# A change to a kernel

A Trainium2 kernel in raw Bass. Each change is traced through the code before it is run; then its result is given, and at the end why.

## The inputs

The reference program's inputs, by name, type and shape:

~~~text
L0_attn_y: float32 [8, 1024, 256]
L0_attn_Wq: float32 [1024, 256]
L0_attn_bq: float32 [1024]
L0_attn_Wk: float32 [1024, 256]
L0_attn_bk: float32 [1024]
L0_attn_Wv: float32 [1024, 256]
L0_attn_bv: float32 [1024]
L0_attn_Wo: float32 [256, 1024]
L0_attn_bo: float32 [256]
L0_ffn_router_w: float32 [64, 256]
L0_ffn_w_gate: float32 [64, 256, 192]
L0_ffn_w_up: float32 [64, 256, 192]
L0_ffn_w_down: float32 [64, 192, 256]
L0_ffn_ws_gate_up: float32 [256, 384]
L0_ffn_ws_down: float32 [192, 256]
~~~

## The kernel

This version passes the check below. Parts that the changes do not touch are left out, as marked.

~~~python
from contextlib import ExitStack
import concourse.bass as bass
from concourse import mybir
F32 = mybir.dt.float32
F32R = mybir.dt.float32r
BF16 = mybir.dt.bfloat16
U32 = mybir.dt.uint32
ALU = mybir.AluOpType
ACT = mybir.ActivationFunctionType
AX = mybir.AxisListType.X
P = 128
B, N, D = 8, 1024, 256
T = B * N
H, DK = 16, 64
# ... lines 15 to 17 left out
E, TOPK, F, C = 64, 8, 192, 128
F2 = F - P
KD = D // P
TILES = T // P
KT = N // P
# ... lines 23 to 25 left out
HALF = 512
UNIT = 4
UNITS = TILES // UNIT
HIGH, LOW = 0, 1
DMA = 16
def alone(engine, met, *waits):
    waits = [(sem, v if isinstance(v, int) else engine.to_reg(v)) for sem, v in waits]
    engine.wait_ge(*met)
    for sem, value in waits:
        engine.wait_ge(sem, value)
def known(v, least):
    return isinstance(v, int) and v < least
def f32(ap):
    return ap.bitcast(F32)
def norm_stage(nc, ctx, io, keep):
    def sb(name, shape, dt=F32):
        return ctx.enter_context(nc.sbuf_tensor(name, shape, dt))
# ... lines 43 to 48 stand in the diff
    x_in = sb("x_in", [P, 2, UNIT, D])
    normed = sb("normed", [P, 2, UNIT, D])
    xt32 = sb("xt32", [P, 2, KD, HALF])
    xt_high = sb("xt_high", [P, 2, KD, HALF], F32R)
    xt_low = sb("xt_low", [P, 2, KD, HALF], F32R)
# ... lines 54 to 73 left out
    top = sb("top", [P, UNIT, TOPK])
# ... lines 75 to 88 left out
    w_stored = sem("w_stored")
# ... lines 90 to 93 left out
    x_loaded = sem("x_loaded")
# ... lines 95 to 102 left out
    logits_ready = sem("logits_ready")
# ... lines 104 to 109 left out
    mask_kept = sem("mask_kept")
# ... lines 111 to 116 left out
    xt_stored = sem("xt_stored")
    weight_stored = sem("weight_stored")
    v_stored = sem("v_stored")
# ... lines 120 to 125 stand in the diff
    block = ctx.enter_context(nc.Block())
    @block.sync
    def _(sp):
# ... lines 129 to 185 left out
        sp.dma_start(io["rows"][T:T + C, :], zeros[:]).then_inc(pads_stored, DMA)
        sp.dma_start(io["moe"][T:T + C, :], zeros[:, 0:D]).then_inc(pads_stored, DMA)
        unit(0, 1, True)
        store_weights(2)
        with sp.Fori(1, UNITS // 2 - 1) as i:
# ... lines 191 to 198 stand in the diff
        sp.wait_ge(weight_stored, DMA * UNITS)
        sp.wait_ge(v_stored, DMA * UNIT * UNITS)
        sp.wait_ge(shared_stored, DMA * UNITS)
    @block.gpsimd
    def _(pool):
        nc.gpsimd.memset(zeros[:], 0.0).then_inc(zeros_set, 1)
        nc.gpsimd.memset(minus_half[:], -0.5).then_inc(ready, 1)
        nc.gpsimd.memset(ident[:], 0.0).then_inc(ready, 1)
        pool.wait_ge(ready, 2)
        nc.gpsimd.affine_select(out=ident[:], in_=ident[:], compare_op=ALU.not_equal, fill=1.0, base=0,
                                pattern=[[-1, P]], channel_multiplier=1).then_inc(ready, 1)
        def power(v):
            pool.wait_ge(var_ready, v + 1)
            nc.gpsimd.tensor_tensor(rstd0[:], var_eps[:], minus_half[:], ALU.pow).then_inc(pow_ready, 1)
        def low_part(v, par):
            pool.wait_ge(xt_highs, v + 1)
            if not known(v, 2):
                pool.wait_ge(xt_stored, DMA * 4 * (v - 1))
            for k in range(KD):
                last = nc.gpsimd.tensor_tensor(xt_low[:, par, k, :], xt32[:, par, k, :], f32(xt_high[:, par, k, :]),
                                               ALU.subtract)
            last.then_inc(xt_lows, 1)
        def unit(i, par, more):
            u = i * 2 + par
            pool.wait_ge(chosen_ready, u + 1)
            nc.gpsimd.tensor_copy(masks[:, bass.ds(u * UNIT, UNIT), :], chosen[:]).then_inc(mask_kept, 1)
# ... lines 225 to 234 stand in the diff
        unit(UNITS // 2 - 1, 0, True)
        unit(UNITS // 2 - 1, 1, False)
    @block.scalar
    def _(act):
        def weight_high(n):
            act.wait_ge(wv_in, DMA * (n + 1))
            if n == 2:
                act.wait_ge(w_stored, DMA * 4)
            nc.scalar.copy((wv if n == 0 else wqk)[:, HIGH], wv32[:]).then_inc(w_high, 1)
# ... lines 244 to 256 left out
        def unit(i, par, more, weights=None):
# ... lines 258 to 306 left out
    def _(dve):
        NORM_LINKS, VEC = 7, 20
# ... lines 309 to 313 left out
            def link(ins, standing=False):
                count[0] += 1
                ins.then_inc(vec, 1)
                if standing:
                    alone(dve, (x_loaded, DMA), (vec, start + count[0]))
                else:
                    dve.wait_ge(vec, start + count[0])
# ... lines 321 to 405 left out
    def _(pe):
# ... lines 407 to 480 left out
        with pe.Fori(1, UNITS // 2 - 1) as i:
            unit(i, 0, True)
# ... lines 483 to 587 stand in the diff
SCORES = 4 * KT
SHUFFLES = 12
QUADS = 4 * SLOTS
ITEMS = ({2: "PJ", 3: "MT", 5: "XT"}, {2: "PJ", 4: "GU"}, {2: "PJ", 3: "MT"}, {2: "PJ", 5: "DN"})
HAS_ITEM = {"PJ": 3, "XT": 1, "GU": 1, "DN": 1}
FILLERS = (((), (), ("RECIP10", "RECIP11")),
           (("RECIP12", "RECIP13"), ("OUT1",), ("TOKEN0", "TOKEN1", "TOKEN2")),
# ... lines 595 to 602 stand in the diff
assert (LOOP1 - LOOP0) % 2 == 0
def run_steps(engine, step):
    for s, flags in HEAD:
# ... lines 606 to 611 left out
def present(name, g, flags):
    fin, att, nxt, prj = flags
# ... lines 614 to 620 left out
SUM_PLACE = (25, 8)
def ring_before(s, place, fin):
    if place < RING:
        last = max(m for m in range(SCORES + 2) if m % RING == place)
        return "score", SCORES * (s - 1) + last - 2 + 1
    before = place - RING
# ... lines 627 to 633 left out
def one(ap, i, pattern, out):
    return ap[bass.ds(i, 1)].rearrange(f"o {pattern} -> {out}", p=P)
# ... lines 636 to 639 left out
def load_tokens(sp, io, keep, p, half):
    if known(p, 1) or not known(p, FIRST_RELOAD):
        cols = slice(half * HALF, (half + 1) * HALF)
        sp.dma_start(f32(keep["x_t"][:, :, :, cols]), one(io["xt"][:, :, :, :, cols], p // PAIRS, "p a k c", "(o p) a k c")
                     ).then_inc(keep["x_loaded"][half], DMA)
def load_weights_of(sp, io, keep, p, par):
    hp = p % PAIRS
    sp.dma_start(f32(keep["w_qk"][:, par]), one(io["wqk"], hp, "p w a k c", "(o p) w a k c")
                 ).then_inc(keep["w_loaded"], DMA)
    sp.dma_start(keep["bias"][:, par, :], one(io["bqk"], hp, "p w", "(o p) w")).then_inc(keep["w_loaded"], DMA)
def attention_stage(nc, ctx, io, keep):
    def sb(name, shape, dt=F32):
        return ctx.enter_context(nc.sbuf_tensor(name, shape, dt))
    def sem(name):
        return ctx.enter_context(nc.semaphore(name))
    psum, ident = keep["psum"], keep["ident"]
# ... lines 656 to 661 stand in the diff
    k_rest = sb("k_rest", [DK + 1, 2, 2, N], F32R)
    high = sb("high", [P, 2, 2, N], F32R)
# ... lines 664 to 671 stand in the diff
    merged = sb("merged", [P, P + 2 * GROUP])
    minus_max = sb("minus_max", [2 * GROUP, 2, P], F32R)
    w_gu = sb("w_gu", [P, 2, KD, 2 * F])
    w_d0 = sb("w_d0", [P, 2, D])
    w_d1 = sb("w_d1", [P, 2, D])
    count_slot = sb("count_slot", [P, 1], U32)
    count_rows = sb("count_rows", [P, P])
# ... lines 679 to 687 left out
    set_up = sem("set_up")
    ones_row = sem("ones_row")
    standing = sem("standing")
    x_loaded, w_loaded = keep["x_loaded"], keep["w_loaded"]
    v_loaded = sem("v_loaded")
    pj_filled = sem("pj_filled")
    highs_ready = sem("highs_ready")
    lows_ready = sem("lows_ready")
    placed = sem("placed")
    quad_filled = sem("quad_filled")
    quad_reduced = sem("quad_reduced")
    turn_filled = (sem("turn_filled0"), sem("turn_filled1"))
    shift_ready = (sem("shift_ready0"), sem("shift_ready1"))
# ... lines 701 to 719 left out
    experts_loaded = sem("experts_loaded")
    slot_copied = sem("slot_copied")
    counts_loaded = sem("counts_loaded")
    tokens_vec = sem("tokens_vec")
# ... lines 724 to 733 stand in the diff
                pe.wait_ge(*((probs_ready, at_most(count, SCORES * NP)) if kind == "score" else (sum_copied, count)))
        def score(s, par, fin, g, i, h):
            half, kt, j = g // 2, GROUP * (g % 2) + i, 8 * g + 2 * i + h
            place = ring_place(g, j)
            out = ring[place % RING]
            ring_free(s, place, fin)
            if j == 0:
                if known(s, 1):
                    pe.wait_ge(ones_row, 1)
                pe.wait_ge(placed, DMA * SHUFFLES * (s + 1))
            keys = slice(kt * P, (kt + 1) * P)
            cols = slice(half * HALF, (half + 1) * HALF)
# ... lines 746 to 776 left out
        def pv(p, par, gg):
# ... lines 778 to 782 left out
            for i in range(GROUP):
                kt = GROUP * (gg % 2) + i
                for h in range(2):
                    rows = slice(DK * h, DK * (h + 1))
# ... lines 787 to 789 left out
        def add_up(s, half, fin):
            place = SUM_PLACE[half]
            ring_free(s, place, fin)
            pe.wait_ge(sums_added, 14 * s if half else 14 * s + 7)
            for h in range(2):
                last = nc.tensor.matmul(ring[place % RING][DK * h:DK * (h + 1), :], ones[:], sums[:, half, h, :],
                                        start=True, stop=True)
            last.then_inc(sum_filled, 1)
        def item(s, par, flags, g, name):
            fin, att, nxt, prj = flags
# ... lines 800 to 806 stand in the diff
                if nxt and not known(reduced - 1, 1):
                    pe.wait_ge(quad_reduced, reduced - 1)
                if which == 0:
# ... lines 810 to 821 stand in the diff
                nc.tensor.transpose(work[:, 2, 0:P], merged[:, 2 * GROUP * half:2 * GROUP * half + P], ident[:]).then_inc(turn_filled[half], 1)
            elif name == "XT":
                pe.wait_ge(quad_reduced, at_most(reduced - 1, QUADS * NP))
                pe.wait_ge(tokens_loaded, DMA * (s + 1))
                for kd in range(KD):
                    last = nc.tensor.transpose(work[:, 1, kd * P:(kd + 1) * P], x_e[:, par, kd * P:(kd + 1) * P], ident[:])
                last.then_inc(xt_filled, 1)
            elif name == "GU":
                pe.wait_ge(quad_reduced, at_most(reduced - 1, QUADS * NP))
                pe.wait_ge(xt_copied, s + 1)
                pe.wait_ge(experts_loaded, 3 * DMA * (s + 1))
                for c in range(3):
                    for kd in range(KD):
                        last = nc.tensor.matmul(work[:, 1, c * P:(c + 1) * P], w_gu[:, par, kd, c * P:(c + 1) * P],
                                                x_et[:, kd, :], start=(kd == 0), stop=(kd == KD - 1))
                last.then_inc(gu_filled, 1)
            elif name == "DN":
                pe.wait_ge(quad_reduced, at_most(reduced - 1, QUADS * NP))
                pe.wait_ge(hidden_ready, s + 1)
# ... lines 841 to 846 stand in the diff
                for n in range(2 * GROUP):
                    if att:
# ... lines 849 to 853 left out
                if g == 0 and fin:
                    add_up(s, 1, fin)
                    pv(s - 1, 1 - par, SLOTS - 1)
                if g == 2 and att:
                    add_up(s, 0, fin)
                if g > 0 and att:
# ... lines 860 to 865 stand in the diff
        def item(s, par, g, name):
            if name == "PJ":
                which, half = g % 2, g // 2
                if g == 0 and not known(s, 0):
                    act.wait_ge(placed, DMA * SHUFFLES * (s + 1))
                act.wait_ge(pj_filled, 4 * (s + 2) + g + 1)
                nc.scalar.activation(high[:, par, which, half * HALF:(half + 1) * HALF], work[:, 0, :],
                                     ACT.Identity, bias=bias[:, par, which:which + 1]).then_inc(highs_ready, 1)
# ... lines 874 to 876 left out
            elif name == "GU":
# ... lines 878 to 881 left out
                nc.scalar.copy(up_gate[:], work[:, 1, 0:3 * P])
                nc.scalar.copy(up_rest[:], work[F2:P, 1, 2 * P:3 * P]).then_inc(gate_ready, 1)
            elif name == "DN":
                act.wait_ge(dn_filled, s + 1)
                if not known(s, 2):
# ... lines 887 to 892 stand in the diff
            if h == 0:
                if i == 0 and not known(4 * s + g - 1, 1):
# ... lines 895 to 900 left out
        def empty(p, half):
# ... lines 902 to 904 left out
            nc.scalar.copy(sum_all[:, half, :], ring[SUM_PLACE[half] % RING]).then_inc(sum_copied, 1)
        def step(s, par, flags):
            fin, att, nxt, prj = flags
            for g in range(SLOTS):
# ... lines 909 to 912 left out
                        item(s, par, g, ITEMS[g][n])
                if g == 0 and fin:
# ... lines 915 to 920 stand in the diff
        nc.vector.memset(ones[:], 1.0).then_inc(set_up, 1)
# ... lines 922 to 927 stand in the diff
                col = 2 * GROUP * (q // GROUP) + GROUP * h + q % GROUP
# ... lines 929 to 946 stand in the diff
                half, n = int(name[-2]), int(name[-1])
                if not (fin if half else att):
# ... lines 949 to 952 left out
                cols = slice(n * P, (n + 1) * P)
                nc.vector.reciprocal(sum_all[:, half, cols], sum_all[:, half, cols]).then_inc(recip_ready, 1)
# ... lines 955 to 978 left out
                    nc.vector.tensor_scalar(count_rows[:], count_rows[:], keep["rank"][:, bass.ds(e, 1)], None,
                                            ALU.is_le).then_inc(tokens_vec, 1)
# ... lines 981 to 988 left out
                    nc.vector.tensor_scalar(token[:, 1 - par:2 - par], n_before[:], keep["valid"][:, bass.ds(e, 1)],
                                            keep["first"][:, bass.ds(e, 1)], ALU.mult, ALU.add
                                            ).then_inc(tokens_ready, 1)
        def step(s, par, flags):
            fin, att, nxt, prj = flags
            for g in range(SLOTS):
# ... lines 995 to 1004 left out
                if prj:
                    low_part(s, par, g)
                for name in FILLERS[g][1]:
                    filler(s, par, flags, name)
                if nxt:
# ... lines 1010 to 1015 stand in the diff
        nc.gpsimd.memset(count_rows[:], 0.0).then_inc(standing, 1)
# ... lines 1017 to 1032 stand in the diff
                        pool.wait_ge(silu_vec, 3 * s + 3)
                        nc.gpsimd.tensor_tensor(silu[:], up_gate[:, P:3 * P], silu[:], ALU.mult).then_inc(gated, 1)
                        pool.wait_ge(gated, s + 1)
                        nc.gpsimd.tensor_tensor(hidden[:, 0:P], up_gate[:, 0:P], silu[:, 0:P], ALU.mult)
                        nc.gpsimd.tensor_tensor(hidden[0:F2, P:2 * P], up_rest[:], silu[0:F2, P:2 * P], ALU.mult
                                                ).then_inc(hidden_ready, 1)
                    pool.wait_ge(probs_ready, SCORES * s + 16 * half + 2 * kt + 2)
                    if kt == 1:
                        if not known(s, 1):
                            pool.wait_ge(sum_copied, 2 * s + half - 1)
                        first = probs[:, 0, :, :]
                    else:
                        first = sums[:, half, :, :]
# ... lines 1046 to 1053 left out
            if att:
# ... lines 1055 to 1057 left out
                alone(pool, (standing, 1), *waits)
                nc.gpsimd.indirect_dma_start(
                    out=io["moe"], out_offset=bass.IndirectOffsetOnAxis(ap=token[:, par:par + 1], axis=0),
                    in_=y_e[:, par, :], in_offset=None, compute_op=ALU.add).then_inc(scattered, DMA)
        def fetch(s, par):
            alone(pool, (standing, 1), (tokens_ready, s + 2))
            nc.gpsimd.indirect_dma_start(
# ... lines 1065 to 1070 stand in the diff
    def _(sp):
        def shift_out(p, par, half):
            if known(p, 1):
                sp.wait_ge(shift_ready[half], p + 1)
            else:
                alone(sp, (standing, 1), (shift_placed[half], DMA * p), (shift_ready[half], p + 1))
            sp.dma_start(f32(q_rest[DK:DK + 1, par, half, :, :]), f32(minus_max[:, half, :])
                         ).then_inc(shift_placed[half], DMA)
        def store(p, half):
            if known(p, 1):
                sp.wait_ge(out_ready, 2 * p + half + 1)
            else:
# ... lines 1083 to 1088 stand in the diff
            p, pp = s + 1, 1 - par
            if nxt:
                waits = [(lows_ready, 4 * (s + 2))]
                if not known(s, 0):
                    waits.append((placed, DMA * SHUFFLES * (s + 1)))
# ... lines 1094 to 1108 stand in the diff
                waits = []
                if not known(s, 0):
                    waits.append((experts_loaded, 3 * DMA * (s + 1)))
# ... lines 1112 to 1124 stand in the diff
                    waits.append((v_loaded, DMA * (s + 1)))
# ... lines 1126 to 1132 stand in the diff
                load_weights_of(sp, io, keep, s + 3, pp)
                load_tokens(sp, io, keep, s + 3, 0)
            if fin:
                store(s - 1, 1)
            if nxt:
                shift_out(s + 1, pp, 0)
            if att:
                store(s, 0)
            if loads:
# ... lines 1142 to 1147 stand in the diff
def output_stage(nc, ctx, io, keep):
    def sb(name, shape, dt=F32):
        return ctx.enter_context(nc.sbuf_tensor(name, shape, dt))
    def sem(name):
        return ctx.enter_context(nc.semaphore(name))
    psum, ident = keep["psum"], keep["ident"]
# ... lines 1154 to 1180 left out
    block = ctx.enter_context(nc.Block())
# ... lines 1182 to 1193 left out
    def _(sp):
        def unit(i, par):
            u = i * 2 + par
            waits = [(ot_loaded[0], DMA * u), (ot_loaded[1], DMA * u), (xm_loaded, 2 * DMA * u)] if not known(u, 1) else []
            if not known(u, 2):
                waits += [(ot_low, 2 * (u - 1)), (rest_ready, u - 1)]
            if waits:
                alone(sp, (loaded_w, DMA), *waits)
            for n in range(2):
                sp.dma_start(ot32[:, par, n * BATCH:(n + 1) * BATCH],
                             io["ot"][bass.ds(i * PAIRS + n * BATCH, BATCH), :, par * HALF:(par + 1) * HALF]
                             .rearrange("h p c -> p h c")).then_inc(ot_loaded[n], DMA)
            if known(u, 1):
                sp.dma_start(bv[:], io["bv"]).then_inc(loaded_b, DMA)
                sp.dma_start(bo[:], io["bo"]).then_inc(loaded_b, DMA)
            sp.dma_start(x_in[:, par], x_v[bass.ds(u, 1)].rearrange(parts)).then_inc(xm_loaded, DMA)
            sp.dma_start(moe[:, par], moe_v[bass.ds(u, 1)].rearrange(parts)).then_inc(xm_loaded, DMA)
        rounds(sp, unit)
    @block.gpsimd
    def _(pool):
        def unit(i, par):
            u = i * 2 + par
            pool.wait_ge(xm_loaded, 2 * DMA * (u + 1))
            if not known(u, 2):
                pool.wait_ge(y_ready, 2 * (u - 1))
            nc.gpsimd.tensor_tensor(rest[:, par], x_in[:, par], moe[:, par], ALU.add).then_inc(rest_ready, 1)
        rounds(pool, unit)
# ... lines 1221 to 1342 left out
def build(nc, io):
    def dram(name, shape):
        return nc.dram_tensor(name, shape, F32, kind="Internal").ap()
# ... lines 1346 to 1352 left out
    with ExitStack() as ctx:
        keep = {
            "psum": ctx.enter_context(nc.psum_tensor("psum", [P, 8, HALF], F32)),
            "ident": ctx.enter_context(nc.sbuf_tensor("ident", [P, P], F32)),
        }
        for name in ("rank", "valid", "first"):
            keep[name] = ctx.enter_context(nc.sbuf_tensor(name, [P, E], F32))
        keep["x_t"] = ctx.enter_context(nc.sbuf_tensor("x_t", [P, 2, KD, N], F32R))
        keep["w_qk"] = ctx.enter_context(nc.sbuf_tensor("w_qk", [P, 2, 2, 2, KD, P], F32R))
        keep["bias"] = ctx.enter_context(nc.sbuf_tensor("bias", [P, 2, 2], F32))
        keep["wo32"] = ctx.enter_context(nc.sbuf_tensor("wo32", [P, PAIRS, D], F32))
        keep["loaded_w"] = ctx.enter_context(nc.semaphore("loaded_w"))
        keep["x_loaded"] = tuple(ctx.enter_context(nc.semaphore(f"xt_loaded{n}")) for n in range(2))
# ... lines 1366 to 1376 stand in the diff
            output_stage(nc, sub, io, keep)
def kernel(**inputs):
# ... lines 1379 to 1394 left out
    io, feed = {}, {}
    for name, v in arrays.items():
        v = np.ascontiguousarray(v)
        feed[f"in_{name}"] = v
        io[name] = nc.dram_tensor(f"in_{name}", v.shape, F32, kind="ExternalInput").ap()
    io["out"] = nc.dram_tensor("out_y", (T, D), F32, kind="ExternalOutput").ap()
# ... lines 1401 to 1403 left out
~~~

## The check

Each version is built for the chip and then run in the instruction-level simulator with its race detector on. The run must end, and the outputs must be finite and agree with the reference within bounds. A version can fail by a data race, a semaphore race, a deadlock, NaN or inf, wrong values, a read of memory that it has not written, or a refusal by the build. The simulator fills memory that was never written with NaN and refuses most reads of bytes that still belong to an earlier tile.

## Change 1, to the kernel above

~~~diff
--- before.py
+++ after.py
@@ -43,6 +43,8 @@
     def sem(name):
         return ctx.enter_context(nc.semaphore(name))
     psum, ident, masks = keep["psum"], keep["ident"], keep["masks"]
+    upto, steps, reach = keep["upto"], keep["steps"], keep["reach"]
+    slot_f, pad_row, expert_i = keep["slot_f"], keep["pad_row"], keep["expert_i"]
     transposed_ps = psum[:, 0:2, :]
     router_ps = psum[:, 2, 0:UNIT * E]
     gate_ps, up_ps, down_ps = psum[:, 3, :], psum[:, 4, :], psum[:, 5, :]
@@ -120,6 +122,7 @@
     shared_stored = sem("shared_stored")
     pads_stored = sem("pads_stored")
     rest_zero = sem("rest_zero")
+    consts = sem("t_consts")
     x_v = io["x"].rearrange("(u t p) d -> u p t d", p=P, t=UNIT)
     rows_v = io["rows"][0:T, :].rearrange("(u t p) d -> u p t d", p=P, t=UNIT)
     moe_v = io["moe"][0:T, :].rearrange("(u t p) d -> u p t d", p=P, t=UNIT)
@@ -191,8 +194,12 @@
             unit(i, 0, True)
             unit(i, 1, True)
         unit(UNITS // 2 - 1, 0, False)
+        sp.wait_ge(w_stored, DMA * 8)
+        load_tokens(sp, io, keep, 0, 0)
+        load_tokens(sp, io, keep, 0, 1)
+        load_weights_of(sp, io, keep, 0, 0)
+        load_weights_of(sp, io, keep, 1, 1)
         unit(UNITS // 2 - 1, 1, False)
-        sp.wait_ge(w_stored, DMA * 8)
         sp.wait_ge(pads_stored, DMA * 2)
         sp.wait_ge(normed_stored, DMA * UNITS)
         sp.wait_ge(xt_stored, DMA * 4 * UNITS)
@@ -225,10 +232,27 @@
             if more:
                 power(u + 1)
                 low_part(u + 1, 1 - par)
+        def table_constants():
+            nc.gpsimd.memset(upto[:], 1.0).then_inc(consts, 1)
+            nc.gpsimd.memset(steps[:], 0.0).then_inc(consts, 1)
+            pool.wait_ge(consts, 2)
+            nc.gpsimd.affine_select(out=upto[:], in_=upto[:], compare_op=ALU.is_ge, fill=0.0, base=0,
+                                    pattern=[[1, P]], channel_multiplier=-1).then_inc(consts, 1)
+            nc.gpsimd.memset(steps[:, 0, TILES:P], 1.0).then_inc(consts, 1)
+            nc.gpsimd.memset(steps[:, 1, TILES:TILES + 1], 1.0).then_inc(consts, 1)
+            nc.gpsimd.iota(reach[:], pattern=[[1, P]], base=0, channel_multiplier=0,
+                           allow_small_or_imprecise_dtypes=True).then_inc(consts, 1)
+            nc.gpsimd.iota(slot_f[:], pattern=[[1, 1]], base=0, channel_multiplier=1,
+                           allow_small_or_imprecise_dtypes=True).then_inc(consts, 1)
+            nc.gpsimd.iota(pad_row[:], pattern=[[1, 1]], base=T, channel_multiplier=1,
+                           allow_small_or_imprecise_dtypes=True).then_inc(consts, 1)
+            nc.gpsimd.iota(expert_i[:], pattern=[[1, E]], base=0, channel_multiplier=0,
+                           allow_small_or_imprecise_dtypes=True).then_inc(consts, 1)
         power(0)
         low_part(0, 0)
         unit(0, 0, True)
         unit(0, 1, True)
+        table_constants()
         with pool.Fori(1, UNITS // 2 - 1) as i:
             unit(i, 0, True)
             unit(i, 1, True)
@@ -483,105 +507,13 @@
             unit(i, 1, True)
         unit(UNITS // 2 - 1, 0, True)
         unit(UNITS // 2 - 1, 1, False)
-def table_stage(nc, ctx, io, keep):
-    def sb(name, shape, dt=F32):
-        return ctx.enter_context(nc.sbuf_tensor(name, shape, dt))
-    def sem(name):
-        return ctx.enter_context(nc.semaphore(name))
-    psum, masks = keep["psum"], keep["masks"]
-    ones = sb("ones_bf", [P, P], BF16)
-    upto = sb("upto", [P, P], BF16)
-    slot_f = sb("slot_f", [P, 1])
-    pad_row = sb("pad_row", [P, 1])
-    expert_i = sb("expert_i", [P, E])
-    counts = sb("counts", [P, E, TILES])
-    carry = sb("carry", [P, E, TILES])
-    running = sb("running", [P, E, TILES])
-    before = sb("before", [P, E, TILES])
-    tile_of = sb("tile_of", [P, E])
-    base = sb("base", [P, E])
-    rows = sb("rows_sb", [P, TILES // 2, P])
-    scratch = sb("scratch_t", [P, E])
-    consts = sem("t_consts")
-    counted = sem("counted")
-    counts_out = sem("counts_out")
-    row_filled = sem("row_filled")
-    rows_out = sem("rows_out")
-    rows_stored = sem("rows_stored")
-    tvec = sem("tvec")
-    block = ctx.enter_context(nc.Block())
-    @block.gpsimd
-    def _(pool):
-        nc.gpsimd.memset(ones[:], 1.0).then_inc(consts, 1)
-        nc.gpsimd.memset(upto[:], 1.0).then_inc(consts, 1)
-        pool.wait_ge(consts, 2)
-        nc.gpsimd.affine_select(out=upto[:], in_=upto[:], compare_op=ALU.is_ge, fill=0.0, base=0,
-                                pattern=[[1, P]], channel_multiplier=-1).then_inc(consts, 1)
-        nc.gpsimd.iota(slot_f[:], pattern=[[1, 1]], base=0, channel_multiplier=1,
-                       allow_small_or_imprecise_dtypes=True).then_inc(consts, 1)
-        nc.gpsimd.iota(pad_row[:], pattern=[[1, 1]], base=T, channel_multiplier=1,
-                       allow_small_or_imprecise_dtypes=True).then_inc(consts, 1)
-        nc.gpsimd.iota(expert_i[:], pattern=[[1, E]], base=0, channel_multiplier=0,
-                       allow_small_or_imprecise_dtypes=True).then_inc(consts, 1)
-        nc.gpsimd.memset(carry[:], 1.0).then_inc(consts, 1)
-        pool.wait_ge(consts, 7)
-        nc.gpsimd.memset(carry[:, :, 0:1], 0.0).then_inc(consts, 1)
-    @block.tensor
-    def _(pe):
-        pe.wait_ge(consts, 1)
-        flat = masks[:].rearrange("p j e -> p (j e)")
-        for n in range(8):
-            nc.tensor.matmul(psum[:, n, :], ones[:], flat[:, n * HALF:(n + 1) * HALF], start=True, stop=True
-                             ).then_inc(counted, 1)
-        pe.wait_ge(consts, 3)
-        for n in range(8):
-            pe.wait_ge(counts_out, n + 1)
-            for g in range(4):
-                j = 4 * n + g
-                last = nc.tensor.matmul(psum[:, n, g * P:(g + 1) * P], flat[:, j * P:(j + 1) * P], upto[:],
-                                        start=True, stop=True)
-            last.then_inc(row_filled, 1)
-    @block.scalar
-    def _(act):
-        for n in range(8):
-            act.wait_ge(counted, n + 1)
-            nc.scalar.copy(counts[:, :, 8 * n:8 * n + 8].rearrange("p e j -> p j e"),
-                           psum[:, n, :].rearrange("p (j e) -> p j e", e=E)).then_inc(counts_out, 1)
-        for n in range(8):
-            act.wait_ge(row_filled, n + 1)
-            nc.scalar.copy(rows[:, 4 * n:4 * n + 4, :], psum[:, n, :].rearrange("p (g q) -> p g q", q=P)
-                           ).then_inc(rows_out, 1)
-    @block.sync
-    def _(sp):
-        load_tokens(sp, io, keep, 0, 0)
-        load_tokens(sp, io, keep, 0, 1)
-        load_weights_of(sp, io, keep, 0, 0)
-        sp.wait_ge(rows_out, 8)
-        sp.dma_start(io["counts"].rearrange("(g r) q -> r g q", r=P), rows[:]).then_inc(rows_stored, DMA)
-        sp.wait_ge(rows_stored, DMA)
-    @block.vector
-    def _(dve):
-        count = [0]
-        def link(ins):
-            count[0] += 1
-            ins.then_inc(tvec, 1)
-            dve.wait_ge(tvec, count[0])
-        dve.wait_ge(consts, 8)
-        dve.wait_ge(counts_out, 8)
-        link(nc.vector.tensor_tensor_scan(running[:].rearrange("p e j -> p (e j)"),
-                                          carry[:].rearrange("p e j -> p (e j)"),
-                                          counts[:].rearrange("p e j -> p (e j)"), 0.0, ALU.mult, ALU.add))
-        link(nc.vector.tensor_scalar(before[:], running[:], slot_f[:, 0:1], None, ALU.is_le))
-        link(nc.vector.tensor_reduce(out=tile_of[:], in_=before[:], axis=AX, op=ALU.add))
-        link(nc.vector.tensor_tensor(before[:], before[:], counts[:], ALU.mult))
-        link(nc.vector.tensor_reduce(out=base[:], in_=before[:], axis=AX, op=ALU.add))
-        nc.vector.tensor_scalar(keep["rank"][:], base[:], -1.0, slot_f[:, 0:1], ALU.mult, ALU.add)
-        link(nc.vector.tensor_scalar(keep["valid"][:], tile_of[:], float(TILES), None, ALU.is_lt))
-        link(nc.vector.tensor_scalar(base[:], tile_of[:], float(P), pad_row[:, 0:1], ALU.mult, ALU.subtract))
-        link(nc.vector.tensor_tensor(base[:], base[:], keep["valid"][:], ALU.mult))
-        link(nc.vector.tensor_scalar(keep["first"][:], base[:], pad_row[:, 0:1], None, ALU.add))
-        link(nc.vector.tensor_scalar(scratch[:], tile_of[:], float(TILES - 1), float(E), ALU.min, ALU.mult))
-        link(nc.vector.tensor_tensor(keep["count_row"][:], scratch[:], expert_i[:], ALU.add))
+        pe.wait_ge(consts, 9)
+        pe.wait_ge(logits_ready, UNITS)
+        pe.wait_ge(mask_kept, UNITS)
+        for j in range(TILES):
+            for n in range(2):
+                nc.tensor.matmul(psum[n * TILES:(n + 1) * TILES, 2, 0:E], steps[:, n, TILES - j:2 * TILES - j],
+                                 masks[:, j, :], start=(j == 0), stop=(j == TILES - 1))
 SLOTS = 4
 GROUP = KT // 2
 RING = 3
@@ -595,8 +527,8 @@
            (("SILU0", "SILU1"), ("SILU2",), ("RECIP00", "RECIP01")),
            (("RECIP02", "RECIP03"), ("OUT0",), ()))
 FULL = (True, True, True, True)
-HEAD = [(-2, (False, False, False, True)), (-1, (False, False, True, True)), (0, (False, True, True, True)),
-        (1, FULL), (2, FULL)]
+SECOND = (2, 3, 1, 0)
+HEAD = [(0, (False, True, True, True)), (1, FULL), (2, FULL)]
 LOOP0, LOOP1 = 3, NP - 3
 TAIL = [(NP - 3, FULL), (NP - 2, (True, True, True, False)), (NP - 1, (True, True, False, False)),
         (NP, (True, False, False, False))]
@@ -656,6 +588,8 @@
     ring = [psum[:, b, :] for b in range(RING)]
     out_ps = psum[:, 3, :]
     work = psum[:, 4:8, :]
+    probs = sb("probs", [P, KT, 2, HALF])
+    sums = sb("sums", [P, 2, 2, HALF])
     q_full = sb("q_full", [P, 2, 2, N], F32R)
     q_rest = sb("q_rest", [DK + 1, 2, 2, 2, HALF], F32R)
     k_full = sb("k_full", [P, 2, 2, N], F32R)
@@ -664,8 +598,6 @@
     low = sb("low", [P, 2, 2, N], F32R)
     x_t, w_qk, bias = keep["x_t"], keep["w_qk"], keep["bias"]
     v_sb = sb("v_sb", [P, 2, KT, P])
-    probs = sb("probs", [P, KT, 2, HALF])
-    sums = sb("sums", [P, 2, 2, HALF])
     out_raw = sb("out_raw", [P, 2, HALF])
     sum_all = sb("sum_all", [P, 2, HALF])
     ones = sb("ones", [P, DK])
@@ -724,10 +656,23 @@
     tokens_ready = sem("tokens_ready")
     tokens_loaded = sem("tokens_loaded")
     scattered = sem("scattered")
+    masks, upto, reach = keep["masks"], keep["upto"], keep["reach"]
+    slot_f, pad_row, expert_i = keep["slot_f"], keep["pad_row"], keep["expert_i"]
+    running, has, earlier = keep["running"], keep["has"], keep["earlier"]
+    tile_of, base, scratch, rows = keep["tile_of"], keep["base"], keep["scratch"], keep["rows_sb"]
+    halves = [slice(0, TILES), slice(TILES, P)]
+    has_ones = sem("has_ones")
+    running_ready = sem("running_ready")
+    earlier_ready = sem("earlier_ready")
+    row_filled = sem("row_filled")
+    rows_out = sem("rows_out")
+    rows_stored = sem("rows_stored")
+    table_filled = sem("table_filled")
+    tvec = sem("tvec")
+    table_ready = sem("table_ready")
     block = ctx.enter_context(nc.Block())
     @block.tensor
     def _(pe):
-        pe.wait_ge(set_up, 4)
         def ring_free(s, place, fin):
             kind, count = ring_before(s, place, fin)
             if not known(count, 1):
@@ -800,7 +745,6 @@
             reduced = QUADS * (s + 1) + 4 * g
             if name == "PJ":
                 which, half = g % 2, g // 2
-                cols = slice(half * HALF, (half + 1) * HALF)
                 out = work[:, 0, :]
                 if known(s, 0) and 4 * (s + 2) + g > 0:
                     pe.wait_ge(lows_ready, 4 * (s + 2) + g)
@@ -810,12 +754,7 @@
                     pe.wait_ge(x_loaded[half], DMA * x_loads(s + 2))
                 if g == 0:
                     pe.wait_ge(w_loaded, 2 * DMA * (s + 3))
-                terms = [(HIGH, HIGH), (LOW, HIGH), (HIGH, LOW)]
-                for j, (wp, xp) in enumerate(terms):
-                    for kd in range(KD):
-                        last = nc.tensor.matmul(out, w_qk[:, par, which, wp, kd, :], x_t[:, xp, kd, cols],
-                                                start=(j == 0 and kd == 0), stop=(j == 2 and kd == KD - 1))
-                last.then_inc(pj_filled, 1)
+                product(out, par, which, half)
             elif name == "MT":
                 half = 0 if g == 2 else 1
                 pe.wait_ge(quad_reduced, reduced)
@@ -841,6 +780,82 @@
                 nc.tensor.matmul(work[:, 1, 0:D], hidden[:, 0:P], w_d0[:, par, :], start=True, stop=False)
                 nc.tensor.matmul(work[:, 1, 0:D], hidden[:, P:2 * P], w_d1[:, par, :], start=False, stop=True
                                  ).then_inc(dn_filled, 1)
+        def product(out, par, which, half):
+            cols = slice(half * HALF, (half + 1) * HALF)
+            terms = [(HIGH, HIGH), (LOW, HIGH), (HIGH, LOW)]
+            for j, (wp, xp) in enumerate(terms):
+                for kd in range(KD):
+                    last = nc.tensor.matmul(out, w_qk[:, par, which, wp, kd, :], x_t[:, xp, kd, cols],
+                                            start=(j == 0 and kd == 0), stop=(j == 2 and kd == KD - 1))
+            last.then_inc(pj_filled, 1)
+        def head():
+            def first_rows(n):
+                if n >= 3:
+                    pe.wait_ge(rows_out, n - 2)
+                for g in range(4):
+                    j = 4 * n + g
+                    last = nc.tensor.matmul(psum[:, 1 + n % 3, g * P:(g + 1) * P], flat[:, j * P:(j + 1) * P], upto[:],
+                                            start=True, stop=True)
+                last.then_inc(row_filled, 1)
+            def table(lo, hi):
+                pe.wait_ge(earlier_ready, 1)
+                for e in range(lo, hi):
+                    for n, part in enumerate(halves):
+                        last = nc.tensor.matmul(psum[:, n, 2 * e:2 * e + 2], earlier[part, e, :], has[part, :, e],
+                                                start=True, stop=True)
+                last.then_inc(table_filled, 1)
+            def first_quad(q):
+                for h in range(2):
+                    if q:
+                        pe.wait_ge(quad_reduced, 2 * (q - 1) + h + 1)
+                    for part in range(2):
+                        head_rows = slice(DK * h, DK * (h + 1))
+                        last = nc.tensor.matmul(work[:, 2 * h + part, :], high[head_rows, 0, 0, q * P:(q + 1) * P],
+                                                high[head_rows, 0, 1, part * HALF:(part + 1) * HALF],
+                                                start=True, stop=True)
+                    last.then_inc(quad_filled, 1)
+            def second_project(g):
+                if g == 1:
+                    pe.wait_ge(shift_ready[0], 1)
+                if g == 2:
+                    pe.wait_ge(table_ready, 1)
+                product(psum[:, SECOND[g], :], 1, g % 2, g // 2)
+            flat = masks[:].rearrange("p j e -> p (j e)")
+            pe.wait_ge(x_loaded[0], DMA)
+            pe.wait_ge(x_loaded[1], DMA)
+            pe.wait_ge(w_loaded, 2 * 2 * DMA)
+            for g in range(SLOTS):
+                if g == 2:
+                    pe.wait_ge(running_ready, 4)
+                product(psum[:, g, :], 0, g % 2, g // 2)
+            pe.wait_ge(highs_ready, 4)
+            first_quad(0)
+            pe.wait_ge(lows_ready, 4)
+            for n in range(3):
+                first_rows(n)
+            for n in range(3, 6):
+                first_rows(n)
+            first_quad(1)
+            for n in range(6, 8):
+                first_rows(n)
+            first_quad(2)
+            pe.wait_ge(rows_out, 7)
+            table(0, E // 4)
+            first_quad(3)
+            table(E // 4, E // 2)
+            pe.wait_ge(set_up, 4)
+            pe.wait_ge(rows_out, 8)
+            pe.wait_ge(quad_reduced, 2 * GROUP)
+            nc.tensor.transpose(psum[:, 3, 0:P], merged[:, 0:P], ident[:]).then_inc(turn_filled[0], 1)
+            first_quad(4)
+            second_project(0)
+            first_quad(5)
+            second_project(1)
+            first_quad(6)
+            second_project(2)
+            second_project(3)
+            first_quad(7)
+            pe.wait_ge(lows_ready, 8)
         def step(s, par, flags):
             fin, att, nxt, prj = flags
             for g in range(SLOTS):
@@ -860,6 +875,7 @@
                     pv(s, par, g - 1)
                 if nxt:
                     quad(s, par, flags, 2 * g + 1)
+        head()
         run_steps(pe, step)
     @block.scalar
     def _(act):
@@ -887,6 +903,26 @@
                     act.wait_ge(scattered, DMA * (s - 1))
                 nc.scalar.activation(y_e[:, par, :], work[:, 1, 0:D], ACT.Copy, scale=x_e[:, par, bass.ds(s + D, 1)]
                                      ).then_inc(y_weighted, 1)
+        def head():
+            act.wait_ge(has_ones, 1)
+            for n, part in enumerate(halves):
+                mine = slice(n * E // 2, (n + 1) * E // 2)
+                nc.scalar.copy(running[part, :], psum[halves[0], 2, mine]).then_inc(running_ready, 1)
+                nc.scalar.copy(has[part, 1, :], psum[halves[1], 2, mine]).then_inc(running_ready, 1)
+            def first_high(s, g, bank):
+                which, half = g % 2, g // 2
+                act.wait_ge(pj_filled, 4 * (s + 2) + g + 1)
+                nc.scalar.activation(high[:, s % 2, which, half * HALF:(half + 1) * HALF], bank,
+                                     ACT.Identity, bias=bias[:, s % 2, which:which + 1]).then_inc(highs_ready, 1)
+            for g in range(SLOTS):
+                first_high(-2, g, psum[:, g, :])
+            for n in range(8):
+                act.wait_ge(row_filled, n + 1)
+                nc.scalar.copy(rows[:, 4 * n:4 * n + 4, :], psum[:, 1 + n % 3, :].rearrange("p (g q) -> p g q", q=P)
+                               ).then_inc(rows_out, 1)
+            for g in range(SLOTS):
+                first_high(-1, g, psum[:, SECOND[g], :])
+            act.wait_ge(rows_stored, DMA * 4)
         def exp(s, g, i, h):
             kt, j = GROUP * (g % 2) + i, 8 * g + 2 * i + h
             act.wait_ge(scores_ready, SCORES * s + j + 1)
@@ -915,6 +951,7 @@
                     empty(s - 1, 1)
                 if g == 2 and att:
                     empty(s, 0)
+        head()
         run_steps(act, step)
     @block.vector
     def _(dve):
@@ -922,6 +959,7 @@
         nc.vector.memset(merged[:], 0.0).then_inc(set_up, 1)
         nc.vector.memset(hidden[:], 0.0).then_inc(set_up, 1)
         nc.vector.memset(w_d1[:], 0.0).then_inc(set_up, 1)
+        nc.vector.memset(has[:, 0, :], 1.0).then_inc(has_ones, 1)
         def reduce(s, q):
             for h in range(2):
                 dve.wait_ge(quad_filled, QUADS * (s + 1) + 2 * q + h + 1)
@@ -929,18 +967,22 @@
                 nc.vector.tensor_reduce(out=merged[:, col:col + 1],
                                         in_=work[:, 2 * h:2 * h + 2, :].rearrange("p b c -> p (b c)"),
                                         axis=AX, op=ALU.max, negate=True).then_inc(quad_reduced, 1)
-        def low_part(s, par, g):
+        def low_part(s, par, g, bank=None):
             which, half = g % 2, g // 2
+            if bank is None:
+                bank = work[:, 0, :]
             cols = slice(half * HALF, (half + 1) * HALF)
             dve.wait_ge(highs_ready, 4 * (s + 2) + g + 1)
             nc.vector.scalar_tensor_tensor(
-                out=low[:, par, which, cols], in0=work[:, 0, :], scalar=bias[:, par, which:which + 1],
+                out=low[:, par, which, cols], in0=bank, scalar=bias[:, par, which:which + 1],
                 in1=f32(high[:, par, which, cols]), op0=ALU.add, op1=ALU.subtract).then_inc(lows_ready, 1)
-        def shift(p, half):
+        def shift(p, half, bank=None):
+            if bank is None:
+                bank = work[:, 2, :]
             dve.wait_ge(turn_filled[half], p + 1)
             if not known(p, 1):
                 dve.wait_ge(shift_placed[half], DMA * p)
-            nc.vector.tensor_copy(minus_max[:, half, :], work[0:2 * GROUP, 2, 0:P]).then_inc(shift_ready[half], 1)
+            nc.vector.tensor_copy(minus_max[:, half, :], bank[0:2 * GROUP, 0:P]).then_inc(shift_ready[half], 1)
         def filler(s, par, flags, name):
             fin, att, nxt, prj = flags
             if name.startswith("RECIP"):
@@ -1010,6 +1052,46 @@
                     reduce(s, 2 * g)
                 for name in FILLERS[g][2]:
                     filler(s, par, flags, name)
+        def table():
+            count = [0]
+            def link(ins):
+                count[0] += 1
+                ins.then_inc(tvec, 1)
+                dve.wait_ge(tvec, count[0])
+            dve.wait_ge(table_filled, 2)
+            found = psum[:, 0:2, 0:E].rearrange("p n (e c) -> p c n e", c=2)
+            nc.vector.tensor_copy(tile_of[:].rearrange("p (n e) -> p n e", n=2), found[:, 0])
+            link(nc.vector.tensor_copy(base[:].rearrange("p (n e) -> p n e", n=2), found[:, 1]))
+            nc.vector.tensor_scalar(keep["rank"][:], base[:], -1.0, slot_f[:, 0:1], ALU.mult, ALU.add)
+            link(nc.vector.tensor_scalar(keep["valid"][:], tile_of[:], float(TILES), None, ALU.is_lt))
+            link(nc.vector.tensor_scalar(base[:], tile_of[:], float(P), pad_row[:, 0:1], ALU.mult, ALU.subtract))
+            link(nc.vector.tensor_tensor(base[:], base[:], keep["valid"][:], ALU.mult))
+            link(nc.vector.tensor_scalar(keep["first"][:], base[:], pad_row[:, 0:1], None, ALU.add))
+            link(nc.vector.tensor_scalar(scratch[:], tile_of[:], float(TILES - 1), float(E), ALU.min, ALU.mult))
+            nc.vector.tensor_tensor(keep["count_row"][:], scratch[:], expert_i[:], ALU.add).then_inc(table_ready, 1)
+        def head():
+            nxt = (False, False, True, True)
+            dve.wait_ge(running_ready, 4)
+            wide = [P, E // 2, P]
+            nc.vector.tensor_tensor(earlier[:], reach[:].rearrange("p (o r) -> p o r", o=1).to_broadcast(wide),
+                                    running[:].rearrange("p (e o) -> p e o", o=1).to_broadcast(wide), ALU.is_ge
+                                    ).then_inc(earlier_ready, 1)
+            for g in range(SLOTS):
+                low_part(-2, 0, g, psum[:, g, :])
+            for q in range(GROUP):
+                reduce(-1, q)
+            table()
+            shift(0, 0, psum[:, 3, :])
+            reduce(-1, 4)
+            low_part(-1, 1, 0, psum[:, SECOND[0], :])
+            reduce(-1, 5)
+            low_part(-1, 1, 1, psum[:, SECOND[1], :])
+            reduce(-1, 6)
+            low_part(-1, 1, 2, psum[:, SECOND[2], :])
+            low_part(-1, 1, 3, psum[:, SECOND[3], :])
+            for n in range(3):
+                filler(-1, 1, nxt, f"TOKEN{n}")
+        head()
         run_steps(dve, step)
     @block.gpsimd
     def _(pool):
@@ -1017,16 +1099,22 @@
         pool.wait_ge(standing, 1)
         nc.gpsimd.memset(f32(k_rest[DK:DK + 1, :, :, :]), 1.0).then_inc(ones_row, 1)
         pool.wait_ge(ones_row, 1)
+        def gather_counts(s):
+            nc.gpsimd.tensor_copy(count_slot[:], keep["count_row"][:, bass.ds(s + 1, 1)]).then_inc(slot_copied, 1)
+            alone(pool, (standing, 1), (slot_copied, s + 2))
+            nc.gpsimd.indirect_dma_start(
+                out=count_rows[:], out_offset=None, in_=io["counts"],
+                in_offset=bass.IndirectOffsetOnAxis(ap=count_slot[:, 0:1], axis=0)).then_inc(counts_loaded, DMA)
+        def head():
+            pool.wait_ge(table_ready, 1)
+            pool.wait_ge(rows_stored, DMA * 4)
+            gather_counts(-1)
+            fetch(-1, 1)
         def step(s, par, flags):
             fin, att, nxt, prj = flags
             if nxt:
-                if not known(s, 0):
-                    pool.wait_ge(tokens_ready, s + 1)
-                nc.gpsimd.tensor_copy(count_slot[:], keep["count_row"][:, bass.ds(s + 1, 1)]).then_inc(slot_copied, 1)
-                alone(pool, (standing, 1), (slot_copied, s + 2))
-                nc.gpsimd.indirect_dma_start(
-                    out=count_rows[:], out_offset=None, in_=io["counts"],
-                    in_offset=bass.IndirectOffsetOnAxis(ap=count_slot[:, 0:1], axis=0)).then_inc(counts_loaded, DMA)
+                pool.wait_ge(tokens_ready, s + 1)
+                gather_counts(s)
             for half in range(2) if att else ():
                 for kt in range(1, KT):
                     if (half, kt) == (1, GROUP):
@@ -1065,6 +1153,7 @@
                 out=x_e[:, 1 - par, :], out_offset=None, in_=io["rows"],
                 in_offset=bass.IndirectOffsetOnAxis(ap=token[:, 1 - par:2 - par], axis=0)
             ).then_inc(tokens_loaded, DMA)
+        head()
         run_steps(pool, step)
         pool.wait_ge(scattered, DMA * NP)
     @block.sync
@@ -1083,6 +1172,38 @@
                 alone(sp, (standing, 1), (out_stored[half], DMA * p), (out_ready, 2 * p + half + 1))
             sp.dma_start(one(io["ot"][:, :, half * HALF:(half + 1) * HALF], p, "p c", "(o p) c"), out_raw[:, half, :]
                          ).then_inc(out_stored[half], DMA)
+        def place(pp):
+            for h in range(2):
+                head_rows = slice(DK * h, DK * (h + 1))
+                top, bottom = slice(0, DK), slice(DK, P)
+                for dst, to, src, which in ((k_full, top, high, 1), (k_full, bottom, high, 1),
+                                            (q_full, top, high, 0), (q_full, bottom, low, 0),
+                                            (k_rest, top, low, 1)):
+                    sp.dma_start(f32(dst[to, pp, h, :]), f32(src[head_rows, pp, which, :])).then_inc(placed, DMA)
+                sp.dma_start(f32(q_rest[0:DK, pp, :, h, :]),
+                             f32(high[head_rows, pp, 0, :]).rearrange("p (n c) -> p n c", c=HALF)).then_inc(placed, DMA)
+        def load_expert(p, pp):
+            sp.dma_start(w_gu[:, pp], one(io["w_gu"], p, "(k p) f", "p (o k) f")).then_inc(experts_loaded, DMA)
+            sp.dma_start(w_d0[:, pp, :], io["w_down"][bass.ds(p, 1), 0:P, :].rearrange("o p d -> (o p) d")
+                         ).then_inc(experts_loaded, DMA)
+            if known(p, 1):
+                sp.wait_ge(set_up, 4)
+            sp.dma_start(w_d1[0:F2, pp, :], io["w_down"][bass.ds(p, 1), P:F, :].rearrange("o p d -> (o p) d")
+                         ).then_inc(experts_loaded, DMA)
+        def load_values(p, pp):
+            sp.dma_start(v_sb[:, pp], one(io["v"], p, "p t c", "(o p) t c")).then_inc(v_loaded, DMA)
+        def head():
+            load_values(0, 0)
+            load_expert(0, 0)
+            sp.wait_ge(lows_ready, 4)
+            place(0)
+            sp.wait_ge(pj_filled, 4)
+            load_weights_of(sp, io, keep, 2, 0)
+            for n in range(4):
+                sp.wait_ge(rows_out, 2 * n + 2)
+                sp.dma_start(io["counts"].rearrange("(g r) q -> r g q", r=P)[:, 8 * n:8 * n + 8, :],
+                             rows[:, 8 * n:8 * n + 8, :]).then_inc(rows_stored, DMA)
+            shift_out(0, 0, 0)
         def step(s, par, flags):
             fin, att, nxt, prj = flags
             loads = prj and not (isinstance(s, int) and s == NP - 3)
@@ -1094,15 +1215,7 @@
                 if not known(s, 1):
                     waits.append((probs_ready, SCORES * s))
                 alone(sp, (standing, 1), *waits)
-                for h in range(2):
-                    rows = slice(DK * h, DK * (h + 1))
-                    top, bottom = slice(0, DK), slice(DK, P)
-                    for dst, to, src, which in ((k_full, top, high, 1), (k_full, bottom, high, 1),
-                                                (q_full, top, high, 0), (q_full, bottom, low, 0),
-                                                (k_rest, top, low, 1)):
-                        sp.dma_start(f32(dst[to, pp, h, :]), f32(src[rows, pp, which, :])).then_inc(placed, DMA)
-                    sp.dma_start(f32(q_rest[0:DK, pp, :, h, :]),
-                                 f32(high[rows, pp, 0, :]).rearrange("p (n c) -> p n c", c=HALF)).then_inc(placed, DMA)
+                place(pp)
             if att:
                 shift_out(s, par, 1)
             if nxt:
@@ -1112,13 +1225,7 @@
                 if not known(s, 1):
                     waits.append((y_weighted, s))
                 alone(sp, (standing, 1), *waits)
-                sp.dma_start(w_gu[:, pp], one(io["w_gu"], p, "(k p) f", "p (o k) f")).then_inc(experts_loaded, DMA)
-                sp.dma_start(w_d0[:, pp, :], io["w_down"][bass.ds(p, 1), 0:P, :].rearrange("o p d -> (o p) d")
-                             ).then_inc(experts_loaded, DMA)
-                if known(s, 0):
-                    sp.wait_ge(set_up, 4)
-                sp.dma_start(w_d1[0:F2, pp, :], io["w_down"][bass.ds(p, 1), P:F, :].rearrange("o p d -> (o p) d")
-                             ).then_inc(experts_loaded, DMA)
+                load_expert(p, pp)
             if nxt:
                 waits = []
                 if not known(s, 0):
@@ -1126,7 +1233,7 @@
                 if not known(s, 1):
                     waits.append((pv_done, 4 * s))
                 alone(sp, (standing, 1), *waits)
-                sp.dma_start(v_sb[:, pp], one(io["v"], p, "p t c", "(o p) t c")).then_inc(v_loaded, DMA)
+                load_values(p, pp)
             if loads:
                 alone(sp, (standing, 1), (w_loaded, 2 * DMA * (s + 3)), (lows_ready, 4 * (s + 2) + 2),
                       (x_loaded[0], DMA * x_loads(s + 2)))
@@ -1142,6 +1249,7 @@
                 alone(sp, (standing, 1), (lows_ready, 4 * (s + 2) + 4), (x_loaded[1], DMA * x_loads(s + 2)))
                 load_tokens(sp, io, keep, s + 3, 1)
         sp.dma_start(keep["wo32"][:], io["wo"].rearrange("(h p) d -> p h d", p=P)).then_inc(keep["loaded_w"], DMA)
+        head()
         run_steps(sp, step)
         for half in range(2):
             sp.wait_ge(out_stored[half], DMA * NP)
@@ -1366,11 +1474,24 @@
         keep["w_loaded"] = ctx.enter_context(nc.semaphore("w_loaded"))
         keep["count_row"] = ctx.enter_context(nc.sbuf_tensor("count_row", [P, E], U32))
         with ExitStack() as mctx:
-            keep["masks"] = mctx.enter_context(nc.sbuf_tensor("masks", [P, TILES, E], BF16))
+            def table(name, shape, dt=F32):
+                keep[name] = mctx.enter_context(nc.sbuf_tensor(name, shape, dt))
+            table("masks", [P, TILES, E], BF16)
+            table("upto", [P, P], BF16)
+            table("steps", [P, 2, P], BF16)
+            table("reach", [P, P])
+            table("slot_f", [P, 1])
+            table("pad_row", [P, 1])
+            table("expert_i", [P, E])
             with ExitStack() as sub:
                 norm_stage(nc, sub, io, keep)
-            with ExitStack() as sub:
-                table_stage(nc, sub, io, keep)
+            table("running", [P, E // 2])
+            table("has", [P, 2, E // 2], BF16)
+            table("earlier", [P, E // 2, P], BF16)
+            table("tile_of", [P, E])
+            table("base", [P, E])
+            table("scratch", [P, E])
+            table("rows_sb", [P, TILES // 2, P])
         with ExitStack() as sub:
             attention_stage(nc, sub, io, keep)
         with ExitStack() as sub:
~~~

### Trace

1. The hunks in order.
- Norm stage: new names `upto`, `steps`, `reach`, `slot_f`, `pad_row`, `expert_i`; semaphore `consts`.
- Norm SP: `w_stored` wait moved up; tokens and weights 0 and 1 loaded before the last unit.
- Norm Pool: `table_constants()`.
- `table_stage` removed; norm PE ends with 128 matmuls into bank 2.
- Steps −2 and −1 leave `HEAD`; `SECOND = (2, 3, 1, 0)`.
- `probs`, `sums` allocated first; nine new semaphores; PE's `set_up` wait moved.
- A `head()` on each engine; `product`, `place`, `load_expert`, `load_values`, `gather_counts` factored out.
- `build`: all tables live in `mctx`, which closes before `attention_stage`.

2. Does `pe.wait_ge(consts, 9)` match? Two memsets, one select, two memsets and four iotas give 9. The rewrites of `upto` and `steps` stand behind `pool.wait_ge(consts, 2)`.

3. Counting matmuls. Column m of the stationary operand is `steps[:, n, 64-j+m]`.
- n=0: 1 for m≥j, the inclusive running count. At j=0 the slice is 64:128, all ones; at j=63 it is 1:65, only m=63.
- n=1: 1 for m=j, the tile's own count.
- Do the two interleaved `start` groups clear each other? One writes partitions 0–63, the other 64–127. The Trainium skill ("PSUM — Partial Sum Buffer") limits the clear to the quadrants written and calls groups in different quadrants independent.
- Bank 2 is `router_ps`; the writes follow `logits_ready` 16 and `mask_kept` 16.
- No increment follows them, so ACT's read rests on the stage boundary, whose code is not printed.

4. Early loads. `io["wqk"]` is read after `w_stored` 128. The order of `io["xt"]` batch 0 after its stores lies in SP's `unit`, which is left out. Four DMAs bring `w_loaded` to 64, PE's wait. `load_weights_of(…, 2, 0)` overwrites parity 0 after `lows_ready` 4 and `pj_filled` 4, past every read of that `w_qk` and `bias`. It brings the count to 96 = `2*DMA*(s+3)` at s=0.

5. Aliasing. Bytes per partition: masks 8192, upto 256, steps 512, reach 512, slot_f 4, pad_row 4, expert_i 256, running 128, has 128, earlier 8192, tile_of, base and scratch 768, rows_sb 16384; sum 35336. `probs` 32768 plus `sums` 8192 is 40960, so if the freed range is reused from its start, only these two overlap the tables. Can `probs` be written while a table is live?
- `exp` follows `act.wait_ge(rows_stored, DMA * 4)`, which covers the DMA reads of `rows`.
- It also waits on `scores_ready`. The scores follow PE's reads of `masks`, `upto`, `earlier`, `has`, and its `table_ready` wait, which covers DVE's reads.
- Pool writes `sums` after `probs_ready`.
Each table is written under its own name before its first read: `running` and `has[:,1]` by ACT, `has[:,0]` by the memset, `rows` by eight copies. How the builder treats a handle used after `mctx` closes is not printed.

6. Banks 0–3 in PE's head.
- `product` g=0,1 takes banks 0,1; g=2 waits `running_ready` 4, the end of ACT's reads of bank 2.
- DVE reads bank g only after `highs_ready` g+1, so never together with ACT.
- `first_rows` follows `lows_ready` 4. Banks for n=0..7 are 1,2,3,1,2,3,1,2; n=3 waits `rows_out` 1, n=7 waits 5, each the previous copy from that bank.
- `table` writes banks 0,1 after `rows_out` 7, the copy of n=6 from bank 1. Its two row halves go to different banks.
- The transpose into bank 3 and `second_project(0)` into bank 2 follow `rows_out` 8.
- g=1 (bank 3) waits `shift_ready[0]`; g=2,3 (banks 1,0) follow `table_ready`.
- Step 0's ring writes follow `lows_ready` 8.
Every reuse has its wait.

7. Table values. `earlier[p,e,r]` is r ≥ `running[p,e]`, the old `is_le` test with the slot on the free axis. Partitions 64–127 hold experts 32–63. Column 2e sums it against ones (`tile_of`), column 2e+1 against counts (`base`). Counts are at most 128, exact in bf16. e runs 0–31, filling columns 0–63, which `found` reads as expert 32n+e. Each matmul is single with `start=True`, so earlier columns keep their data. `has` reaches PE through `has_ones` → `running_ready` 4 → `earlier_ready`. The unlinked `tile_of` and `rank` instructions are each followed by a linked one before any dependent access; the same PSUM page states that the VectorE queue is strict FIFO.

8. Quads. `first_quad(1)` waits `quad_reduced` 1, 2; q=4 waits 7, 8; q=7 waits 13, 14. DVE's head reduces q=0–6, giving 14. Is `reduce(-1, 7)` lost? Step 0's "MT" at g=0 waits `reduced` = 16, and the printed line in `step` reduces only `2*g`. At g=2 the same wait is 16(s+1)+8, so the odd quad is reduced at the start of the next slot; that line is left out. The head therefore stops where a normal step stops.

9. `merged`. With the `set_up` wait moved, the first `reduce` follows its memset through the later `has` memset and `running_ready` 4. The transpose reads columns 0–127 after `quad_reduced` 8; `reduce(-1, 4)` writes column 8 only after `shift` has waited on `turn_filled[0]`.

10. Cycles? DVE's `table()` needs `table_filled` 2, which needs only `quad_reduced` 6 and `rows_out` 7. `low_part(-1,1,0)` needs `highs_ready` 5, `pj_filled` 5, both behind `quad_reduced` 8, already given. `low_part` g=2 needs `second_project(2)`, behind `quad_reduced` 12. The TOKEN fillers come after `lows_ready` 8; Pool's gather needs `table_ready` and `rows_stored` 64, neither dependent on them. The chain has no loop.

11. Counters at step 0: `pj_filled`, `highs_ready`, `lows_ready` 8 = 4(s+2); `placed` 192; `experts_loaded` 48; `v_loaded` 16; `slot_copied` 1; `tokens_loaded` 16. All equal the waits printed for s=0. `rows_stored` is waited on only at its full 64. Store n waits `rows_out` 2n+2, the copies of groups 8n to 8n+7. `place(0)` reads `high` parity 0, rewritten only after `placed` 192.

12. Legality. The new Pool instructions touch SBUF only; DVE's PSUM inputs are one per instruction; both inputs of the `is_ge` start at partition 0. The removed `cols` is defined again in `product`. Growth in the norm stage is about 1.5 KiB, none in attention.

13. Weighing. No printed line gives an unordered access, a wrong count or a cycle. The riskiest new access is `exp` writing `probs` over the freed tables, closed by `act.wait_ge(rows_stored, DMA * 4)` and the `table_ready` → `scores_ready` chain. What remains lies in unprinted places: use of freed handles and the early read of `io["xt"]`. The version is expected to pass.

Verdict before the run: it passes the check (chance of passing: 70 in 100).

### Result

The version passed the check. It also gave the right result on a Trainium2 chip.

## Why change 1 passed

A near version failed with a data race:

~~~text
PsumBankConflict: PSUM bank conflict (core 0): PE WRITE(psum) and the earlier Activation READ(psum) both use PSUM bank 1, partitions 0-31, and nothing orders them: the earlier instruction is Activation instruction #311 and engine PE is only synchronized with Activation instructions through #310.
Prior Instruction I-4695 : ACT Activation wait:S[pj_filled]>=7 out=[dt.float32r@high_set+2560:[[4096, 128], [1, 512]]] in=[dt.float32@psum_set+512:[[4096, 128], [1, 512]], dt.float32@bias_set+2:[[4, 128], [1, 1]], 1, 0] func=ActivationFunctionType.Identity  update:S[highs_ready]++1
[cut]
~~~

From that version to this one:

~~~diff
--- before.py
+++ after.py
@@ -856,4 +856,5 @@
             second_project(3)
             first_quad(7)
+            pe.wait_ge(lows_ready, 8)
         def step(s, par, flags):
             fin, att, nxt, prj = flags
~~~

The fragile place is the hand-over from `head()` to step 0 on PE. `SECOND = (2, 3, 1, 0)` puts the second projections in banks 2, 3, 1, 0. ACT empties them in `first_high(-1, g, psum[:, SECOND[g], :])`, then DVE reads them in `low_part`. Banks 0–2 are also the `ring` (`RING = 3`) that step 0's scores write. The printed waits of `score` do not order those writes after the head's reads.

The closing line is `pe.wait_ge(lows_ready, 8)`. Each `low_part` waits for `highs_ready` and increments `lows_ready` on its own instruction. The value 8 therefore means that all ACT and DVE reads of these banks are complete.

The near version lacks only that line. Its prior instruction waits for `pj_filled`>=7 = 4·1+2+1, so s=−1, g=2 and bank `SECOND[2]` = 1. That matches `psum_set+512` and "PSUM bank 1". The output `high_set+2560` is parity 1 (2048), which 0, half 1 (512). The PE write is cut from the message; it is likely step 0's score into `ring[1]`.

The rule comes from the message and from the Trainium skill ("PSUM — Partial Sum Buffer"): two engines in one bank and quadrant must be ordered by a semaphore, and when their accesses overlap in time the chip raises a collision error. No chip run of the near version is shown.

The trace in hindsight. Step 6 decided it, with "Step 0's ring writes follow `lows_ready` 8", the line the near version lacks. Step 13 nevertheless ranked `exp` over the freed tables as riskiest; no run tests that access separately.

Two steps overstate, without effect on the verdict. Step 11 says that all its counters equal the waits printed for s=0, but of those printed waits the first on `pj_filled` and on `highs_ready` is for 9 and the first on `slot_copied` for 2, each one above the listed value and reached by step 0's own increment. Step 10 says that `table_filled` 2 needs only `quad_reduced` 6 and `rows_out` 7, but PE's `table` also waits for `earlier_ready` 1 and stands behind `lows_ready` 4; DVE gives both before its own `table()`, so no cycle arises.

Several steps rested on left-out lines or inference: step 3 (the stage boundary), step 4 (the order of `io["xt"]` stores), step 5 (where freed bytes are reused, and handles used after `mctx` closes) and step 8 (the unprinted odd `reduce`). The pass settles these for the build and the simulator, and the chip run gave the right result.

To carry over. When a hand-written prologue borrows PSUM banks that the steady loop owns, list each borrowed bank's last reader and find the wait that holds the loop's first write to it. The ring's own bank-free waits here count only loop events.
